# A change to a kernel

A Trainium2 kernel in raw Bass. Each change is traced through the code before it is run; then its result is given, and at the end why.

## The inputs

From the reference program:

~~~python
kernel_name = 'mk_conv_attn_hybrid_d2_conv_nhwc256_r4_418cd7'
~~~

The reference program's inputs, by name, type and shape:

~~~text
x: float32 [32, 56, 56, 64]
L0_conv_kernel: float32 [3, 3, 64, 64]
L1_attn_Wk: float32 [64, 64]
L1_attn_bk: float32 [64]
L1_attn_Wq: float32 [64, 64]
L1_attn_bq: float32 [64]
L1_attn_Wv: float32 [64, 64]
L1_attn_bv: float32 [64]
L1_attn_Wr: float32 [64, 64]
L1_attn_br: float32 [64]
L1_ffn_Wg: float32 [64, 8]
L1_ffn_bg: float32 [8]
L1_ffn_W1: float32 [8, 64, 256]
L1_ffn_b1: float32 [8, 256]
L1_ffn_W2: float32 [8, 256, 64]
L1_ffn_b2: float32 [8, 64]
~~~

## The kernel

This version passes the check below. Parts that the changes do not touch are left out, as marked.

~~~python
from contextlib import ExitStack
import concourse.bass as bass
from concourse import mybir
F32 = mybir.dt.float32
I32 = mybir.dt.int32
U32 = mybir.dt.uint32
ALU = mybir.AluOpType
ACT = mybir.ActivationFunctionType
AX = mybir.AxisListType
IMAGES, HW, C = 32, 56, 64
PAIRS = IMAGES // 2
TOKENS = HW * HW
ALL = IMAGES * TOKENS
J = TOKENS // 64
NB = 7
JB = J // NB
BL = JB * 64
ROWS = HW // NB
TQ, TR = 112, 28
LC = 112
CH = BL // LC
NCH = NB * CH
PADW, PADH = HW + 2, HW + 1
E, HID = 8, 256
EPS = 1e-5
CONV_EPS = 0.001
GROUPS = 64 // 8
NEG = -3.0e38
CLASSES = E * (E - 1) // 2
BLK = 512
BT = BLK // 128
RW = 132
COL_X, COL_W, COL_ID = C, 2 * C, 2 * C + 2
NOWHERE = 0xFFFFFF
OPENED = -(-2 * TOKENS // BLK)
NO_BLOCK = CLASSES + OPENED * PAIRS
FIRST_TURN = 5
PER_TURN = 12
BLOCKS = ALL // BLK + CLASSES
TURNS = PAIRS + 2
TAIL0 = PER_TURN * (TURNS - FIRST_TURN)
TAIL = BLOCKS - TAIL0
RING = 4
SLOTS = 256
assert SLOTS >= BLOCKS + 2
assert PER_TURN % RING == 0 and TAIL % RING == 0
EARLY, QUEUED = 7, 2
def guaranteed(pairs):
    return -((CLASSES * (BLK - 1) - pairs * 2 * TOKENS) // BLK)
for turn_ in range(FIRST_TURN, TURNS):
    taken = PER_TURN * (turn_ - FIRST_TURN)
    assert guaranteed(turn_ - 2) >= taken + EARLY + 2
    assert guaranteed(turn_ - 1) >= taken + PER_TURN + 2
GUESS = float(0x5f3759df - 0x400000 + 0x40000000)
SPAN = 688.6
BATCHES = tuple((b,) for b in range(NB))
GROUPS_OF_ROWS = tuple((i, k) for i in range(2) for k in range(NB))
HALVES = tuple((b, half) for b in range(NB) for half in range(2))
STEPS = (
    ("clear", ((),), 0, dict(sp=(67, 1.07))),
    ("tx", GROUPS_OF_ROWS, 0, dict(pe=(36.9, 8.85), act=(32.1, 9.13))),
    ("raw_free", ((0, 0), (0, 1), (1, 0), (1, 1)), 0, dict(sp=(96.1, 35.39))),
    ("stats", tuple((i, k) for i in range(2) for k in range(4)), 0, dict(dve=(100.4, 16.45))),
    ("gs", ((),), 0, dict(pe=(221.7, 2.77), act=(342.5, 0), dve=(225.9, 0.14))),
    ("gs_end", ((),), 0, dict(dve=(233, 0.31))),
    ("norm", tuple((r,) for r in range(4)), 0, dict(act=(243.8, 8.07))),
    ("cv", BATCHES, 0, dict(pe=(281.6, 44.75), act=(286.1, 45.1))),
    ("tok", ((),), 1, dict(sp=(-86.6, 3.41))),
    ("yt", BATCHES, 1, dict(pe=(-27.6, 11.23), dve=(-2.5, 7.52))),
    ("ln_m", tuple((0, b) for b in range(NB)), 1, dict(dve=(6.2, 9.32))),
    ("ln_x", tuple((0, b) for b in range(NB)), 1, dict(dve=(125.6, 5.25))),
    ("ln_sq", tuple((0, b) for b in range(NB)), 1, dict(act=(100.4, 7.91))),
    ("ln_v", tuple((0, b) for b in range(NB)), 1, dict(dve=(132.5, 5.02))),
    ("ln_r", ((0,),), 1, dict(dve=(171.4, 3.5))),
    ("ln_c", tuple((0, b) for b in range(NB)), 1, dict(dve=(180.2, 12.78))),
    ("k", BATCHES, 1, dict(pe=(195.5, 13.03), dve=(203.1, 11.31))),
    ("qv", HALVES, 1, dict(pe=(198.2, 6.22), act=(200.3, 5.88), dve=(203.8, 5.97))),
    ("qs", BATCHES, 1, dict(dve=(210.7, 11.81))),
    ("kmax", ((),), 1, dict(dve=(275.1, 0.89))),
    ("exp", ((0,), (1,)), 1, dict(act=(278.5, 3.99))),
# ... lines 81 to 110 left out
BLOCK_STEPS = (("b_h0", dict(pe=0, act=0.08)), ("b_ev", dict(act=0.08)), ("b_h1", dict(pe=0.39, act=0.41)),
               ("b_xt", dict(pe=0.25, act=0.32)), ("b_y0", dict(pe=0.45)), ("b_yt", dict(pe=0.52, dve=0.57)),
               ("b_ld", dict(sp=0.54)), ("b_y1", dict(pe=0.66)), ("b_sc", dict(pool=0.77)))
BLOCK_KINDS = tuple(name for name, _ in BLOCK_STEPS)
BLOCK_AT = (0, 72.2, 153.9, 213.5, 267.4, 301.6, 388.6, 413.3, 448.8, 522.3, 538, 653.6, 688.6)
# ... lines 116 to 118 left out
        for name, at in BLOCK_STEPS:
            if engine in at:
                steps.append((BLOCK_AT[i] + at[engine] * (BLOCK_AT[i + 1] - BLOCK_AT[i]), len(steps), name, (i,), 0))
    for name, args, behind, at in STEPS:
# ... lines 123 to 129 left out
def tail_steps(engine):
    return [name for _, name in sorted((at[engine], name) for name, at in BLOCK_STEPS if engine in at)]
PROGRAMS = {engine: program(engine) for engine in ("pe", "act", "dve", "pool", "sp")}
PRE_KINDS = ("tx", "gs", "cv", "yt", "k", "qv", "qb", "kt", "cx", "m", "out", "xg", "lg", "rt", "qt")
FILLS = [(name,) + args for name, args, _ in PROGRAMS["pe"] if name in PRE_KINDS]
BEHIND = {(name,) + args: behind for name, args, behind in PROGRAMS["pe"] if name in PRE_KINDS}
LAST_FILL = ("qt", "end")
BANKS = 4
FULL = max(BEHIND.values())
TURN_FILLS = [[f for f in FILLS if 0 <= t - BEHIND[f] < PAIRS] for t in range(TURNS)]
TURN_FILLS[-1].append(LAST_FILL)
BEHIND[LAST_FILL] = TURNS - PAIRS
FILLS_BEFORE = [sum(len(f) for f in TURN_FILLS[:t]) for t in range(TURNS)]
assert FULL < FIRST_TURN and len(FILLS) % BANKS == 0, (len(FILLS), FILLS_BEFORE)
assert all(max(behind for _, _, behind in PROGRAMS[e]) <= TURNS - PAIRS for e in PROGRAMS)
GATE_A, ROUTE_A, GATE_B, ROUTE_B, ROUTE_C, ROUTE_D = 12, 8, 8, 9, 4, 6
QUEUE_A, QUEUE_B, LAST_A = 11, 1, 3
SORTED = GATE_A + ROUTE_A + GATE_B + ROUTE_B + ROUTE_C + ROUTE_D
NG = SORTED + QUEUE_A + QUEUE_B
GATE_AT = {"gate_a": 0, "route_a": GATE_A, "gate_b": GATE_A + ROUTE_A, "route_b": GATE_A + ROUTE_A + GATE_B,
           "route_c": SORTED - ROUTE_C - ROUTE_D, "route_d": SORTED - ROUTE_D, "queue_a": SORTED,
           "queue_b": NG - QUEUE_B, "last_a": NG, "last_q": NG + LAST_A, "last_b": NG + LAST_A + QUEUE_A}
GATE_LEN = {"gate_a": GATE_A, "route_a": ROUTE_A, "gate_b": GATE_B, "route_b": ROUTE_B, "route_c": ROUTE_C,
            "route_d": ROUTE_D, "queue_a": QUEUE_A, "queue_b": QUEUE_B, "last_a": LAST_A, "last_q": QUEUE_A,
            "last_b": QUEUE_B}
def build_program(nc, x, conv, Wk, bk, Wq, bq, Wv, bv, Wr, br, Wg, bg, W1, b1, W2, b2, out):
    ctx = ExitStack()
    with ctx:
        def sb(name, shape, dt=F32):
            return ctx.enter_context(nc.sbuf_tensor(name, shape, dt))
        def sem(name):
            return ctx.enter_context(nc.semaphore(name))
        rows = nc.dram_tensor("rows", ((NO_BLOCK + 1) * BLK, RW), F32)
        w1x = nc.dram_tensor("w1x", (E * C, HID + 1), F32)
        w2x = nc.dram_tensor("w2x", (E * 128, 2 * C + 2), F32)
        x_tok = sb("x_tok", [128, J, C])
        raw = sb("raw", [128, TR, 128])
        xpad = sb("xpad", [128, 2, PADH, PADW])
        QT = sb("QT", [128, NCH, 128])
        VT = sb("VT", [128, NCH, 128])
        KT = sb("KT", [128, 2, CH, 128])
# ... lines 171 to 180 left out
        R = sb("R", [128, J, RW])
# ... lines 182 to 184 left out
        Q = sb("Q", [128, 2, BL])
# ... lines 186 to 205 left out
        filler = sb("filler", [128, RW])
# ... lines 207 to 210 left out
        before = sb("before", [128, 128])
# ... lines 212 to 234 left out
        conv_raw = conv_y[:, 512:512 + 384].rearrange("p (w m) -> p w m", w=6)
        conv_abs = conv_y[:, 896:896 + 384].rearrange("p (w m) -> p w m", w=6)
        bv_mask = conv_y[:, 1280:1408]
        psum = ctx.enter_context(nc.psum_tensor("psum", [128, 8, 512], F32))
        HB0, PRE0, YB, TB = 0, 2, 6, 7
        def sems(names):
            return {name: sem(name) for name in names.split()}
        S = sems("weights_loaded consts_pool consts_dve weights_t tables_stored "
                 "x_loaded raw_loaded00 raw_loaded01 raw_loaded10 raw_loaded11 "
                 "pre_full0 pre_full1 pre_full2 pre_full3 pre_free0 pre_free1 pre_free2 pre_free3 "
                 "gn_dve norm_act mean_dve centred_dve var_dve rsqrt_dve normed_dve ln_act v_act qs_dve kmax_dve exp_act "
                 "qmul_pool ctx_dve "
                 "xn_act loading gate_dve ids_pool gate_act sorting cleared scattered0 scattered1 scattered2 scattered3 "
                 "scattered4 scattered5 scattered6 queue_end "
                 "rows_in0 rows_in1 rows_in2 rows_in3 w_in0 w_in1 w_in2 w_in3 "
                 "xt_full xt_free h_full h_ready y_full y_free yt_full yt_free o_ready o_step "
                 "o_begun o_stored0 o_stored1")
        PER = dict(x_loaded=16, raw_loaded00=32, raw_loaded01=32, raw_loaded10=32, raw_loaded11=32,
                   gn_dve=19, norm_act=4, mean_dve=2 * NB, centred_dve=2 * NB, var_dve=2 * NB, rsqrt_dve=24,
                   normed_dve=2 * NB, ln_act=2 * NB, v_act=2 * NB,
                   qs_dve=4 * NB, kmax_dve=2, exp_act=2, qmul_pool=NB, ctx_dve=1,
                   gate_dve=NG, cleared=16, xn_act=NB, ids_pool=1, gate_act=1)
        PER.update({f"scattered{b}": 16 * JB for b in range(NB)})
        def at(name, n, c):
            value = n * PER[name] + max(c, 0)
            return S[name], max(value, 0) if isinstance(value, int) else value
        def place(n, fill):
            turn = n + BEHIND[fill]
            if isinstance(turn, int):
                k = FILLS_BEFORE[turn] + TURN_FILLS[turn].index(fill)
                return k % BANKS, k // BANKS
            k = FILLS.index(fill) + FILLS_BEFORE[FULL] - FULL * len(FILLS)
            return k % BANKS, turn * (len(FILLS) // BANKS) + k // BANKS
        def bank_of(n, *fill):
            return psum[:, PRE0 + place(n, fill)[0], :]
        def filled(n, *fill):
            if isinstance(n, int) and n < 0:
                return S["pre_full0"], 0
            bank, before_ = place(n, fill)
            return S[f"pre_full{bank}"], before_ + 1
        def empty(n, *fill):
            bank, before_ = place(n, fill)
            return S[f"pre_free{bank}"], before_
        def emptied(n, *fill):
            if isinstance(n, int) and n < 0:
                return S["pre_free0"], 0
            bank, before_ = place(n, fill)
            return S[f"pre_free{bank}"], before_ + 1
        def drained(n, *fills, by=None):
            last = {}
            for fill in sorted(fills, key=lambda f: (BEHIND[f], FILLS.index(f))):
                bank, before_ = place(n, fill)
                last[bank] = before_ + 1
            return [(S[f"pre_free{bank}"], value) for bank, value in last.items()
                    if by is None or place(n, by)[0] != bank]
        def latest(kind, n, steps):
            last = {}
            for offset, fill in sorted(steps, key=lambda s: (s[0] + BEHIND[s[1]], FILLS.index(s[1]))):
                if not (isinstance(n, int) and n + offset < 0):
                    bank, before_ = place(n + offset, fill)
                    last[bank] = before_ + 1
            return [(S[f"{kind}{bank}"], value) for bank, value in last.items()]
        def all_filled(n, *steps):
            return latest("pre_full", n, steps)
        def all_drained(n, *steps):
            return latest("pre_free", n, steps)
        def pre_free(n, fill):
            return S[f"pre_free{place(n, fill)[0]}"]
        def all_scattered(eng, n):
            for b in range(NB):
                eng.wait_ge(*at(f"scattered{b}", n, 0))
        def block_at(q4, i):
            return q4 + i // RING, i % RING
        def blocks_done(name, block, per=1, more=0):
            q4, i = block
            value = q4 * (RING * per) + (i * per + more)
            return S[name], max(value, 0) if isinstance(value, int) else value
        def ring_done(name, block, ring, per):
            q4, i = block
            value = q4 * (RING // ring * per) + (i // ring + 1) * per
            return S[f"{name}{i % ring}"], max(value, 0) if isinstance(value, int) else value
        xp = x.rearrange("(n i) h w c -> n i (h w c)", i=2)
        out_rows = out.rearrange("n h w c -> (n h w) c")
        def turns(name, eng, pre, blk, begin, last, end):
            def turn(n, blocks):
                for step, args, behind in PROGRAMS[name]:
                    if step in BLOCK_KINDS:
                        if blocks:
                            blk(step, *block_at(turn_block(n), args[0]), n, args[0])
                    elif not isinstance(n, int) or 0 <= n - behind < PAIRS:
                        pre(n - behind, step, *args)
# ... lines 326 to 332 left out
            for n in range(PAIRS - 1, TURNS):
                turn(n, True)
            if last is not None:
                last()
            with eng.Fori(0, TAIL // RING) as m:
                for i in range(RING):
                    for step in tail_steps(name):
                        blk(step, m + TAIL0 // RING, i, None, i)
            end()
        LAST = block_at(BLOCKS // RING, -1)
        def turn_block(n):
            return (n - FIRST_TURN) * (PER_TURN // RING)
        block = ctx.enter_context(nc.Block())
        @block.sync
        def _(sp):
            def row(n):
                return n if isinstance(n, int) else bass.ds(n, 1)
            def pre(n, name, *a):
                if name == "clear":
                    if isinstance(n, int) and n == 0:
                        sp.wait_ge(S["consts_dve"], 1)
                        load_raw(0, 0, 0)
                        load_raw(0, 0, 1)
                        sp.wait_ge(S["consts_pool"], POOL_CONSTS)
                        load_tok(0)
                        clear(0, CLASSES)
                        clear(NO_BLOCK, 1)
                    clear(n * OPENED + CLASSES, OPENED)
                if name == "tok" and not (isinstance(n, int) and n == 0):
                    for free in all_drained(n, *((-1, ("out", b)) for b in range(NB - BANKS, NB))):
                        sp.wait_ge(*free)
                        sp.sem_inc(S["loading"], 1)
                    load_tok(n)
                if name == "raw_free":
                    i, part = a
                    if i == 0 or not isinstance(n, int) or n + 1 < PAIRS:
                        sp.wait_ge(*filled(n, "tx", i, 3 if part == 0 else 6))
                        sp.sem_inc(S["loading"], 1)
                        load_raw(n + i, 1 - i, part)
            def clear(first, blocks):
                if isinstance(first, int):
                    dst = rows[first * BLK:(first + blocks) * BLK, :]
                else:
                    dst = rows[bass.ds(first * BLK, blocks * BLK), :]
                sp.dma_start(dst.rearrange("(k p) w -> p k w", p=128),
                             filler[:, :].unsqueeze(1).to_broadcast([128, blocks * BT, RW])).then_inc(S["cleared"], 16)
            def load_raw(n, i, part):
                src = xp[row(n), i]
                if not isinstance(n, int):
                    src = src.rearrange("o m -> (o m)")
                r = slice(16 * part, min(16 * part + 16, TR))
                body = src.rearrange("(q r c) -> q r c", q=TQ, r=TR)
                loaded = S[f"raw_loaded{i}{part}"]
                sp.dma_start(raw[0:TQ, r, 64:128], body[:, r]).then_inc(loaded, 16)
                sp.dma_start(raw[2:TQ, r, 0:64], body[0:TQ - 2, r]).then_inc(loaded, 16)
            def load_tok(n):
                src = xp[row(n)]
                if not isinstance(n, int):
                    src = src.rearrange("o i m -> (o i) m")
                src = src.rearrange("i (p j c) -> (i p) j c", p=64, c=C)
                sp.dma_start(x_tok[:, :, :], src).then_inc(S["x_loaded"], 16)
            def load_block(q4, i):
                r = i
                k = q4 * RING + i
                one = slice(k, k + 1) if isinstance(k, int) else bass.ds(k, 1)
                first = sp.value_load(q_base[0:1, one], min_val=0, max_val=NO_BLOCK * BLK)
                src = rows[bass.ds(first, BLK), :].rearrange("(p t) w -> p t w", t=BT)
                sp.dma_start(xb[:, r, :, :], src).then_inc(S[f"rows_in{r}"], 16)
                for half in range(2):
                    e = sp.value_load(q_pair[half:half + 1, one], min_val=0, max_val=E - 1)
                    sp.dma_start(w1b[64 * half:64 * half + 64, r, :], w1x[bass.ds(e * C, C), :]) \
                        .then_inc(S[f"w_in{r}"], 16)
                    sp.dma_start(w2b[:, r, half, :], w2x[bass.ds(e * 128, 128), :]).then_inc(S[f"w_in{r}"], 16)
            def begin():
                sp.wait_ge(S["tables_stored"], 32)
                sp.wait_ge(*emptied(FIRST_TURN - 3, "qt"))
                all_scattered(sp, FIRST_TURN - 2)
                load_block(0, 0)
                load_block(0, 1)
            def blk(name, q4, i, n, slot):
                if name != "b_ld":
                    return
                if n is not None and slot in (0, EARLY):
                    for b in range(NB):
                        sp.wait_ge(*at(f"scattered{b}", n - 2 if slot == 0 else n - 1, 0))
                        sp.sem_inc(S["loading"], 1)
                if n is not None and slot == QUEUED:
                    sp.wait_ge(*emptied(n - 2, "qt"))
                    sp.sem_inc(S["loading"], 1)
                if isinstance(n, int) and n == TURNS - 1 and slot == PER_TURN - 1:
                    sp.wait_ge(S["queue_end"], 1)
                if not (isinstance(q4, int) and q4 == 0 and i < 2):
                    sp.wait_ge(*ring_done("o_stored", block_at(q4, i - 2), 2, 16 * BT))
                    sp.sem_inc(S["loading"], 1)
                load_block(*block_at(q4, i + 2))
            def end():
                sp.wait_ge(*ring_done("o_stored", block_at(*LAST), 2, 16 * BT))
                sp.wait_ge(*ring_done("o_stored", block_at(LAST[0], LAST[1] - 1), 2, 16 * BT))
                for r in (0, 1):
                    sp.wait_ge(S[f"rows_in{r}"], 16 * (BLOCKS // RING + 1))
                    sp.wait_ge(S[f"w_in{r}"], 64 * (BLOCKS // RING + 1))
            turns("sp", sp, pre, blk, begin, None, end)
        @block.gpsimd
        def _(pool):
            count = 0
            def const(ins):
                nonlocal count
                count += 1
                ins.then_inc(S["consts_pool"], 1)
                pool.wait_ge(S["consts_pool"], count)
            const(pool.memset(ident[:, :], 0.0))
            const(pool.affine_select(out=ident[:, :], in_=ident[:, :], compare_op=ALU.not_equal, fill=1.0,
# ... lines 445 to 474 left out
            def pre(n, name, *a):
                if name == "qn":
                    b = a[0]
                    pool.wait_ge(*at("qs_dve", n, 2 * NB + 2 * b + 2))
                    q = QT[0:LC, CH * b:CH * b + CH, :].rearrange("p c (g k) -> p (c g) k", k=GROUPS)
                    pool.tensor_tensor(q, q, q_sum[:, b % 2, :].unsqueeze(2).to_broadcast(
                        [LC, CH * 16, GROUPS]), ALU.mult).then_inc(S["qmul_pool"], 1)
                elif name == "ids":
                    all_scattered(pool, n)
                    ids = R[:, :, COL_ID].bitcast(I32)
                    pool.tensor_tensor(ids, ids, step_id[:, :].to_broadcast([128, J]), ALU.add) \
                        .then_inc(S["ids_pool"], 1)
                elif name == "sorted":
                    pool.wait_ge(*at("ids_pool", n, 1))
                    pool.wait_ge(*at("xn_act", n, NB))
                    pool.wait_ge(*at("gate_dve", n, SORTED))
                    pool.wait_ge(*at("cleared", n, 16 * 3))
                    pool.sem_inc(S["sorting"], 1)
                elif name == "sc":
                    j = a[0]
                    pool.indirect_dma_start(
                        rows[:, :], bass.IndirectOffsetOnAxis(ap=place_at[:, j:j + 1], axis=0), R[:, j, :], None) \
                        .then_inc(S[f"scattered{j // JB}"], 16)
            def scatter_out(q4, i):
                pool.wait_ge(*blocks_done("o_ready", (q4, i), 1, 1))
                pool.sem_inc(S["o_begun"], 1)
                for t in range(BT):
                    pool.indirect_dma_start(
                        out_rows, bass.IndirectOffsetOnAxis(ap=xb[:, i, t, COL_ID:COL_ID + 1].bitcast(U32), axis=0),
                        o_sb[:, i % 2, t, :], None, bounds_check=ALL - 1, oob_is_err=False) \
                        .then_inc(S[f"o_stored{i % 2}"], 16)
            def blk(name, q4, i, n, slot):
                if name == "b_sc" and not (isinstance(q4, int) and q4 == 0 and i == 0):
                    scatter_out(*block_at(q4, i - 1))
            turns("pool", pool, pre, blk, None, None, lambda: scatter_out(*LAST))
        @block.scalar
        def _(act):
            loads = 0
            def load(dst, src):
                nonlocal loads
                act.dma_start(dst, src, allow_slow_non_contiguous=True).then_inc(S["weights_loaded"], 16)
                loads += 1
            act.wait_ge(S["consts_dve"], 3)
            for i in range(2):
                h = slice(64 * i, 64 * i + 64)
# ... lines 520 to 536 left out
            def pre(n, name, *a):
# ... lines 538 to 540 left out
                    act.dma_start(w1x[:, :].rearrange("(e d) m -> d e m", e=E), w1_raw[0:C, :, :]) \
                        .then_inc(S["tables_stored"], 16)
                    act.dma_start(w2x[:, :].rearrange("(e p) m -> p e m", e=E), w2_raw[:, :, :]) \
                        .then_inc(S["tables_stored"], 16)
                if name == "ln_sq":
                    layer, b = a
                    k = NB * layer + b
                    act.wait_ge(*at("centred_dve", n, k + 1))
                    act.wait_ge(*at("var_dve", n, k))
                    js = slice(JB * b, JB * b + JB)
                    act.activation(ln_sq[:, :, :], xc[:, js, :] if layer == 0 else R[:, js, COL_X:COL_X + C], ACT.Square) \
                        .then_inc(S["ln_act"], 1)
                elif name == "norm":
                    act.wait_ge(*at("gn_dve", n, 19))
                    r = a[0]
                    for i in range(2):
                        scale, shift = gn[:, 14 + i:15 + i], gn[:, 16 + i:17 + i]
                        for h in ((slice(0, 128),) if r > 0 else (slice(64, 128), slice(0, 64))):
                            part = xpad[h, i, 14 * r + int(r == 0 and h.start == 0):14 * r + 14, 1:1 + HW]
                            ins = act.activation(part, part, ACT.Identity, bias=shift[h, :], scale=scale[h, :])
                    ins.then_inc(S["norm_act"], 1)
                elif name == "qv":
                    b, half = a
                    act.wait_ge(*filled(n, name, b, half))
                    part = bank_of(n, name, b, half)[0:LC, :].rearrange("p (c w m) -> p c w m", c=2, w=2)
                    c0 = CH * b + 2 * half
                    act.copy(VT[0:LC, c0:c0 + 2, :], part[:, :, 1, :]).then_inc(S["v_act"], 1)
                elif name == "kt":
                    b = a[0]
# ... lines 570 to 573 left out
                elif name == "gate_e":
                    act.wait_ge(*at("gate_dve", n, GATE_A))
                    act.activation(g[:, 5, :], g[:, 4, :], ACT.Exp).then_inc(S["gate_act"], 1)
                elif name == "tx":
                    i, grp = a
# ... lines 579 to 607 left out
                elif name == "xg":
                    b = a[0]
                    act.wait_ge(*at("normed_dve", n, NB + b + 1))
                    act.copy(R[:, JB * b:JB * b + JB, COL_X:COL_X + C], ln_x[:, b % 2, :, :]) \
                        .then_inc(S["xn_act"], 1)
                    act.wait_ge(*filled(n, name, b))
                    if b >= 2:
                        act.wait_ge(*filled(n, "lg", b - 2))
                    else:
                        act.wait_ge(*filled(n - 1, "lg", NB - 1))
                    act.copy(xgT[:, b % 2, 0:384], bank_of(n, name, b)[:, 0:384])
                    act.copy(xgT[0:64, b % 2, 384:512], bank_of(n, name, b)[0:64, 384:512]) \
                        .then_inc(pre_free(n, fill), 1)
            def gelu(q4, i, q):
                for e in range(2):
                    if e == 0:
                        act.wait_ge(*blocks_done("h_full", (q4, i), 2, q + 1))
                        act.wait_ge(*blocks_done("y_full", block_at(q4, i - 2), 1, 1))
                        act.wait_ge(*ring_done("w_in", (q4, i), RING, 64))
                    act.activation(h_sb[:, i % 2, e, q, :], psum[:, HB0 + e, :], ACT.Gelu,
                                   bias=w2b[:, i, e, 2 * C + q:2 * C + q + 1]).then_inc(S["h_ready"], 1)
            def evacuate(q4, i):
                act.wait_ge(*blocks_done("y_full", (q4, i), 1, 1))
                act.wait_ge(*blocks_done("yt_full", block_at(q4, i - 2), 1, 1))
                act.activation(y_sb[:, i % 2, :], psum[:, YB, :], ACT.Identity,
                               bias=w1b[:, i, HID:HID + 1]).then_inc(S["y_free"], 1)
            def turned(q4, i):
                act.wait_ge(*blocks_done("xt_full", (q4, i), 1, 1))
                act.wait_ge(*blocks_done("h_full", block_at(q4, i - 2), 2, 2))
                act.copy(xts[0:C, i % 2, :], psum[COL_X:COL_W, TB, :])
                act.copy(xts[C:128, i % 2, :], psum[COL_X:COL_W, TB, :]).then_inc(S["xt_free"], 1)
            def blk(name, q4, i, n, slot):
                if name in ("b_h0", "b_h1"):
                    gelu(q4, i, int(name[-1]))
                elif name == "b_ev" and not (isinstance(q4, int) and q4 == 0 and i == 0):
                    evacuate(*block_at(q4, i - 1))
                elif name == "b_xt":
                    turned(*block_at(q4, i + 1))
            turns("act", act, pre, blk, lambda: turned(0, 0), None, lambda: evacuate(*LAST))
        @block.tensor
        def _(pe):
            pe.wait_ge(S["consts_pool"], POOL_CONSTS)
            def prepare_weights():
                pe.wait_ge(S["weights_loaded"], 16 * WEIGHT_LOADS)
                for w in range(4):
                    ins = pe.transpose(psum[:, 0, 128 * w:128 * w + 128], w_raw[:, w, :], ident[:, :])
                ins.then_inc(S["weights_t"], 1)
                pe.wait_ge(S["consts_dve"], DVE_CONSTS - 1)
                pe.matmul(psum[:, 0, 0:128], bv_mask, WT4[:, 3, :], start=True, stop=True).then_inc(S["weights_t"], 1)
                pe.wait_ge(S["consts_dve"], DVE_CONSTS)
            def pre(n, name, *a):
                if name not in PRE_KINDS:
# ... lines 660 to 664 left out
                if name == "tx":
                    i, grp = a
                    if grp in (0, 4):
                        pe.wait_ge(*at(f"raw_loaded{i}{grp // 4}", n, 32))
                    for r in range(4):
                        ins = pe.transpose(dst[:, TQ * r:TQ * r + TQ], raw[0:TQ, 4 * grp + r, :],
# ... lines 671 to 684 left out
                elif name == "yt":
                    b = a[0]
                    for free in drained(n, *(("cv", k) for k in range(NB - BANKS, NB)), by=(name,) + a):
                        pe.wait_ge(*free)
                    cols = conv_y[:, :].rearrange("k (p j) -> k j p", j=J)
                    for j in range(JB):
# ... lines 691 to 719 left out
                elif name == "cx":
                    b = a[0]
                    for free in drained(n, ("kt", b), by=(name,) + a):
                        pe.wait_ge(*free)
                    for c in range(CH):
                        ins = pe.matmul(dst[:, 0:128], VT[0:LC, CH * b + c, :], KT[0:LC, b % 2, c, :],
# ... lines 726 to 729 left out
                elif name == "out":
                    b = a[0]
                    for free in drained(n, ("m",), ("qb", b), by=(name,) + a):
                        pe.wait_ge(*free)
                    ins = pe.matmul(dst[:, 0:BL], mix[:, :], Q[:, b % 2, :], start=True, stop=True)
                elif name == "xg":
# ... lines 736 to 741 left out
                elif name == "lg":
                    b = a[0]
                    for free in drained(n, ("xg", b), by=(name,) + a):
                        pe.wait_ge(*free)
                    for m in range(4):
                        k, o = (128 if m < 3 else 64), 2 * E * m
                        ins = pe.matmul(dst[:, o:o + k // C * E], xgT[0:k, b % 2, 128 * m:128 * m + 128],
                                        Wg2[0:k, 0:k // C, :].rearrange("p a e -> p (a e)"), start=True, stop=True)
                elif name == "rt":
                    pe.wait_ge(*at("gate_dve", n, GATE_A + ROUTE_A))
                    ins = pe.matmul(dst[:, 0:CLASSES], (ones if a[0] == 0 else before)[:, :], cnt[:, :],
                                    start=True, stop=True)
                elif name == "qt":
                    pe.wait_ge(*at("gate_dve", n, GATE_AT["last_b" if a else "queue_b"]))
                    for half in range(2):
                        o = 128 * half
# ... lines 758 to 761 left out
            def hidden(q4, i, q):
                if q == 0:
                    pe.wait_ge(*ring_done("w_in", (q4, i), RING, 64))
                    pe.wait_ge(*blocks_done("xt_free", (q4, i), 1, 1))
                pe.wait_ge(*blocks_done("h_ready", (q4, i), 4, 2 * q))
                for e in range(2):
                    h = slice(64 * e, 64 * e + 64)
                    ins = pe.matmul(psum[:, HB0 + e, :], w1b[h, i, 128 * q:128 * q + 128], xts[h, i % 2, :],
                                    start=True, stop=True)
                ins.then_inc(S["h_full"], 1)
            def outputs(q4, i, q):
                pe.wait_ge(*blocks_done("h_ready", (q4, i), 4, 2 * q + 2))
                if q == 0:
                    pe.wait_ge(*blocks_done("y_free", block_at(q4, i - 1), 1, 1))
                for e in range(2):
                    ins = pe.matmul(psum[64 * e:64 * e + 64, YB, :], w2b[:, i, e, C * q:C * q + C],
                                    h_sb[:, i % 2, e, q, :], start=(q == 0), stop=(q == 1))
                if q == 1:
                    ins.then_inc(S["y_full"], 1)
            def turn_in(q4, i):
                pe.wait_ge(*ring_done("rows_in", (q4, i), RING, 16))
                pe.wait_ge(*blocks_done("yt_free", block_at(q4, i - 3), 1, 1))
                for t in range(BT):
                    ins = pe.transpose(psum[:, TB, 128 * t:128 * t + 128], xb[:, i, t, 0:COL_W], ident[:, :])
                ins.then_inc(S["xt_full"], 1)
            def turn_out(q4, i, last=False):
                pe.wait_ge(*blocks_done("y_free", (q4, i), 1, 1))
                pe.wait_ge(*blocks_done("xt_free", (q4, i), 1, 3))
                for t in range(BT):
                    ins = pe.transpose(psum[:, TB, 128 * t:128 * t + 128], y_sb[:, i % 2, 128 * t:128 * t + 128],
                                       ident[:, :])
                ins.then_inc(S["yt_full"], 1)
            def blk(name, q4, i, n, slot):
                if name in ("b_h0", "b_h1"):
                    hidden(q4, i, int(name[-1]))
                elif name in ("b_y0", "b_y1"):
                    outputs(q4, i, int(name[-1]))
                elif name == "b_xt":
                    turn_in(*block_at(q4, i + 1))
                elif name == "b_yt" and not (isinstance(q4, int) and q4 == 0 and i == 0):
                    turn_out(*block_at(q4, i - 1))
            def end():
                q4, i = LAST
                pe.wait_ge(*blocks_done("y_free", LAST, 1, 1))
                pe.wait_ge(*blocks_done("yt_free", block_at(q4, i - 1), 1, 1))
                pe.wait_ge(*blocks_done("xt_free", LAST, 1, 2))
                for t in range(BT):
                    ins = pe.transpose(psum[:, TB, 128 * t:128 * t + 128], y_sb[:, i % 2, 128 * t:128 * t + 128],
                                       ident[:, :])
                ins.then_inc(S["yt_full"], 1)
            def finish_queue():
                pre(PAIRS - 1, "qt", "end")
            turns("pe", pe, pre, blk, lambda: turn_in(0, 0), finish_queue, end)
        @block.vector
        def _(dve):
            count = 0
            def const(ins, hold=True):
                nonlocal count
                count += 1
                ins.then_inc(S["consts_dve"], 1)
                if hold:
                    dve.wait_ge(S["consts_dve"], count)
            const(dve.memset(raw[:, :, :], 0.0))
            const(dve.memset(conv_y[:, 0:512 + 384], 0.0))
# ... lines 826 to 832 left out
            const(dve.memset(pair_row[:, :, :], 0.0))
            dve.wait_ge(S["consts_pool"], POOL_CONSTS)
            const(dve.tensor_copy(cls[:, 0, :], class_row[:, :]))
            for k in range(1, E):
# ... lines 837 to 857 left out
            def rsqrt(done, v, y, t):
                done(dve.tensor_scalar(y.bitcast(I32), v.bitcast(I32), 1, None, ALU.logical_shift_right))
                done(dve.tensor_scalar(y.bitcast(I32), y.bitcast(I32), -1.0, GUESS, ALU.mult, ALU.add))
                for _ in range(3):
                    done(dve.tensor_tensor(t, y, y, ALU.mult))
                    done(dve.tensor_tensor(t, t, v, ALU.mult))
                    done(dve.scalar_tensor_tensor(y, t, 1.5, y, ALU.add, ALU.mult))
            def ln(n, name, layer, b=0):
# ... lines 866 to 870 left out
                if name == "ln_m":
                    for free in drained(n, ("yt", b) if layer == 0 else ("out", b)):
                        dve.wait_ge(*free)
                    dve.tensor_reduce(sums[:, js], src, AX.X, ALU.add).then_inc(S["mean_dve"], 1)
                elif name == "ln_x":
# ... lines 876 to 883 left out
                    def done(ins):
                        nonlocal steps
                        steps += 1
                        ins.then_inc(S["rsqrt_dve"], 1)
                        dve.wait_ge(*at("rsqrt_dve", n, steps))
# ... lines 889 to 891 left out
                else:
                    if layer == 0:
                        normed = centred
                    else:
                        normed = ln_x[:, b % 2, :, :]
                        if b < 2:
                            dve.wait_ge(*filled(n - 1, "xg", NB - 1))
                            dve.wait_ge(*at("xn_act", n, 0))
                        else:
                            dve.wait_ge(*filled(n, "xg", b - 2))
                            dve.wait_ge(*at("xn_act", n, b - 1))
                    dve.tensor_tensor(normed, centred, rstd[:, js].unsqueeze(2).to_broadcast([128, JB, C]), ALU.mult) \
                        .then_inc(S["normed_dve"], 1)
            def gate(n, name):
                steps = GATE_AT[name]
                last = name.startswith("last")
                def done(ins):
                    nonlocal steps
                    steps += 1
                    ins.then_inc(S["gate_dve"], 1)
                    dve.wait_ge(*at("gate_dve", n, steps))
                def each(k):
                    return g[:, k, :].unsqueeze(2).to_broadcast([128, J, E])
# ... lines 915 to 920 left out
                def per_token(v):
                    return v.unsqueeze(2).to_broadcast([128, CLASSES, J])
                def per_slot(v):
                    return v.unsqueeze(1).to_broadcast([128, 2, CLASSES])
                if name == "gate_a":
                    dve.wait_ge(*filled(n, "qb", NB - 1))
                    for free in drained(n, *(("lg", b) for b in range(NB))):
                        dve.wait_ge(*free)
                    done(dve.tensor_reduce(g[:, 0, :], logits, AX.X, ALU.max))
                    done(dve.tensor_tensor(t, logits, each(0), ALU.is_equal))
# ... lines 931 to 951 left out
                elif name == "gate_b":
                    dve.wait_ge(*at("gate_act", n, 1))
                    done(dve.tensor_scalar(g[:, 6, :], g[:, 5, :], 1.0, None, ALU.add))
                    done(dve.reciprocal(g[:, 7, :], g[:, 6, :]))
# ... lines 956 to 961 left out
                elif name == "route_b":
                    dve.wait_ge(*filled(n, "rt", 0))
                    dve.tensor_tensor(level_now, level, bank_of(n, "rt", 0)[:, 0:CLASSES], ALU.add) \
                        .then_inc(pre_free(n, ("rt", 0)), 1)
                    done(dve.scalar_tensor_tensor(adj, block, float(BLK), level, ALU.mult, ALU.add))
                    dve.wait_ge(*filled(n, "rt", 1))
                    dve.tensor_tensor(adj, adj, bank_of(n, "rt", 1)[:, 0:CLASSES], ALU.add) \
                        .then_inc(pre_free(n, ("rt", 1)), 1)
# ... lines 970 to 1012 left out
                elif name in ("queue_b", "last_b"):
                    fill = ("qt", "end") if last else ("qt",)
                    dve.wait_ge(*filled(n, *fill))
                    src = bank_of(n, *fill)
                    if last:
# ... lines 1018 to 1028 left out
            def pre(n, name, *a):
# ... lines 1030 to 1038 left out
                if name == "stats":
                    i, k = a
                    for free in drained(n, *(("tx", i, grp) for grp in range(NB))):
                        dve.wait_ge(*free)
                    if k < 3:
                        for r in range(3 * k, min(3 * k + 3, NB)):
# ... lines 1045 to 1054 left out
                elif name == "gs":
                    dve.wait_ge(*filled(n, name, *a))
                    dve.tensor_copy(gn[:, 4:12], bank_of(n, name)[:, 0:8]) \
                        .then_inc(pre_free(n, fill), 1)
# ... lines 1059 to 1064 left out
                    def done(ins):
                        nonlocal steps
                        steps += 1
                        ins.then_inc(S["gn_dve"], 1)
                        dve.wait_ge(*at("gn_dve", n, steps))
# ... lines 1070 to 1172 left out
            def blk(name, q4, i, n, slot):
                if name == "b_yt" and not (isinstance(q4, int) and q4 == 0 and i == 0):
                    combine(*block_at(q4, i - 1))
            def finish_queue():
                for name in ("last_a", "last_q", "last_b"):
                    gate(PAIRS - 1, name)
            turns("dve", dve, pre, blk, None, finish_queue, lambda: combine(*LAST))
WEIGHT_LOADS = 2 * 10 + 2 + 2 + 4
POOL_CONSTS = 2 + 3 + 10 + 2 + 4 + 2 + 2
DVE_CONSTS = 3 + E + 6 + 3 * (E - 1) + 3 + 6 + 3
_INS = ['x', 'L0_conv_kernel', 'L1_attn_Wk', 'L1_attn_bk', 'L1_attn_Wq', 'L1_attn_bq', 'L1_attn_Wv', 'L1_attn_bv',
        'L1_attn_Wr', 'L1_attn_br', 'L1_ffn_Wg', 'L1_ffn_bg', 'L1_ffn_W1', 'L1_ffn_b1', 'L1_ffn_W2', 'L1_ffn_b2']
def kernel(**inputs):
# ... lines 1186 to 1191 left out
    for name in _INS:
        a = np.ascontiguousarray(inputs[name])
        arrays[f"in_{name}"] = a
        args.append(nc.dram_tensor(f"in_{name}", a.shape, mb.dt.from_np(a.dtype), kind="ExternalInput").ap())
    args.append(nc.dram_tensor("out_0", (IMAGES, HW, HW, C), mb.dt.float32, kind="ExternalOutput").ap())
# ... lines 1197 to 1200 left out
~~~

## The check

Each version is built for the chip and then run in the instruction-level simulator with its race detector on. The run must end, and the outputs must be finite and agree with the reference within bounds. A version can fail by a data race, a semaphore race, a deadlock, NaN or inf, wrong values, a read of memory that it has not written, or a refusal by the build. The simulator fills memory that was never written with NaN and refuses most reads of bytes that still belong to an earlier tile. The race detector takes semaphore waits and drains, with what follows from them, as order. Queue order serves between TensorE's matmuls and transposes, except in the row-tile case below; on another engine it does not order a compute instruction's write after an earlier compute instruction's read, whatever the distance. It also counts as data races, when nothing orders them, two engines on one PSUM bank and 32-partition quadrant, reads included; two matmuls from different row tiles of one tiling mode into one bank and quadrant; and two Pool instructions in which different Q7 cores both read or both write the same 16 partitions, the cores being counted from each operand's start partition. A wait on an engine's compute instruction covers its earlier compute instructions. Most reads of SBUF or PSUM bytes last written under another tensor's name are refused, padding included.

## Change 1, to the kernel above

~~~diff
--- before.py
+++ after.py
@@ -57,15 +57,15 @@
 GROUPS_OF_ROWS = tuple((i, k) for i in range(2) for k in range(NB))
 HALVES = tuple((b, half) for b in range(NB) for half in range(2))
 STEPS = (
-    ("clear", ((),), 0, dict(sp=(67, 1.07))),
+    ("clear", ((),), 0, dict(act=(67, 1.07))),
     ("tx", GROUPS_OF_ROWS, 0, dict(pe=(36.9, 8.85), act=(32.1, 9.13))),
-    ("raw_free", ((0, 0), (0, 1), (1, 0), (1, 1)), 0, dict(sp=(96.1, 35.39))),
+    ("raw_free", ((0, 0), (0, 1), (1, 0), (1, 1)), 0, dict(act=(64, 30))),
     ("stats", tuple((i, k) for i in range(2) for k in range(4)), 0, dict(dve=(100.4, 16.45))),
     ("gs", ((),), 0, dict(pe=(221.7, 2.77), act=(342.5, 0), dve=(225.9, 0.14))),
     ("gs_end", ((),), 0, dict(dve=(233, 0.31))),
     ("norm", tuple((r,) for r in range(4)), 0, dict(act=(243.8, 8.07))),
     ("cv", BATCHES, 0, dict(pe=(281.6, 44.75), act=(286.1, 45.1))),
-    ("tok", ((),), 1, dict(sp=(-86.6, 3.41))),
+    ("tok", ((),), 1, dict(act=(-86.6, 3.41))),
     ("yt", BATCHES, 1, dict(pe=(-27.6, 11.23), dve=(-2.5, 7.52))),
     ("ln_m", tuple((0, b) for b in range(NB)), 1, dict(dve=(6.2, 9.32))),
     ("ln_x", tuple((0, b) for b in range(NB)), 1, dict(dve=(125.6, 5.25))),
@@ -342,55 +342,42 @@
         LAST = block_at(BLOCKS // RING, -1)
         def turn_block(n):
             return (n - FIRST_TURN) * (PER_TURN // RING)
+        def row(n):
+            return n if isinstance(n, int) else bass.ds(n, 1)
+        def clear(eng, first, blocks):
+            if isinstance(first, int):
+                dst = rows[first * BLK:(first + blocks) * BLK, :]
+            else:
+                dst = rows[bass.ds(first * BLK, blocks * BLK), :]
+            eng.dma_start(dst.rearrange("(k p) w -> p k w", p=128),
+                          filler[:, :].unsqueeze(1).to_broadcast([128, blocks * BT, RW])).then_inc(S["cleared"], 16)
+        def load_raw(eng, n, i, part):
+            src = xp[row(n), i]
+            if not isinstance(n, int):
+                src = src.rearrange("o m -> (o m)")
+            r = slice(16 * part, min(16 * part + 16, TR))
+            body = src.rearrange("(q r c) -> q r c", q=TQ, r=TR)
+            loaded = S[f"raw_loaded{i}{part}"]
+            eng.dma_start(raw[0:TQ, r, 64:128], body[:, r]).then_inc(loaded, 16)
+            eng.dma_start(raw[2:TQ, r, 0:64], body[0:TQ - 2, r]).then_inc(loaded, 16)
+        def load_tok(eng, n):
+            src = xp[row(n)]
+            if not isinstance(n, int):
+                src = src.rearrange("o i m -> (o i) m")
+            src = src.rearrange("i (p j c) -> (i p) j c", p=64, c=C)
+            eng.dma_start(x_tok[:, :, :], src).then_inc(S["x_loaded"], 16)
         block = ctx.enter_context(nc.Block())
         @block.sync
         def _(sp):
-            def row(n):
-                return n if isinstance(n, int) else bass.ds(n, 1)
+            sp.wait_ge(S["consts_dve"], 1)
+            load_raw(sp, 0, 0, 0)
+            load_raw(sp, 0, 0, 1)
+            sp.wait_ge(S["consts_pool"], POOL_CONSTS)
+            load_tok(sp, 0)
+            clear(sp, 0, CLASSES)
+            clear(sp, NO_BLOCK, 1)
             def pre(n, name, *a):
-                if name == "clear":
-                    if isinstance(n, int) and n == 0:
-                        sp.wait_ge(S["consts_dve"], 1)
-                        load_raw(0, 0, 0)
-                        load_raw(0, 0, 1)
-                        sp.wait_ge(S["consts_pool"], POOL_CONSTS)
-                        load_tok(0)
-                        clear(0, CLASSES)
-                        clear(NO_BLOCK, 1)
-                    clear(n * OPENED + CLASSES, OPENED)
-                if name == "tok" and not (isinstance(n, int) and n == 0):
-                    for free in all_drained(n, *((-1, ("out", b)) for b in range(NB - BANKS, NB))):
-                        sp.wait_ge(*free)
-                        sp.sem_inc(S["loading"], 1)
-                    load_tok(n)
-                if name == "raw_free":
-                    i, part = a
-                    if i == 0 or not isinstance(n, int) or n + 1 < PAIRS:
-                        sp.wait_ge(*filled(n, "tx", i, 3 if part == 0 else 6))
-                        sp.sem_inc(S["loading"], 1)
-                        load_raw(n + i, 1 - i, part)
-            def clear(first, blocks):
-                if isinstance(first, int):
-                    dst = rows[first * BLK:(first + blocks) * BLK, :]
-                else:
-                    dst = rows[bass.ds(first * BLK, blocks * BLK), :]
-                sp.dma_start(dst.rearrange("(k p) w -> p k w", p=128),
-                             filler[:, :].unsqueeze(1).to_broadcast([128, blocks * BT, RW])).then_inc(S["cleared"], 16)
-            def load_raw(n, i, part):
-                src = xp[row(n), i]
-                if not isinstance(n, int):
-                    src = src.rearrange("o m -> (o m)")
-                r = slice(16 * part, min(16 * part + 16, TR))
-                body = src.rearrange("(q r c) -> q r c", q=TQ, r=TR)
-                loaded = S[f"raw_loaded{i}{part}"]
-                sp.dma_start(raw[0:TQ, r, 64:128], body[:, r]).then_inc(loaded, 16)
-                sp.dma_start(raw[2:TQ, r, 0:64], body[0:TQ - 2, r]).then_inc(loaded, 16)
-            def load_tok(n):
-                src = xp[row(n)]
-                if not isinstance(n, int):
-                    src = src.rearrange("o i m -> (o i) m")
-                src = src.rearrange("i (p j c) -> (i p) j c", p=64, c=C)
-                sp.dma_start(x_tok[:, :, :], src).then_inc(S["x_loaded"], 16)
+                pass
             def load_block(q4, i):
                 r = i
                 k = q4 * RING + i
@@ -550,6 +537,21 @@
                     js = slice(JB * b, JB * b + JB)
                     act.activation(ln_sq[:, :, :], xc[:, js, :] if layer == 0 else R[:, js, COL_X:COL_X + C], ACT.Square) \
                         .then_inc(S["ln_act"], 1)
+                elif name == "clear":
+                    if isinstance(n, int) and n == 0:
+                        act.wait_ge(S["consts_pool"], POOL_CONSTS)
+                    clear(act, n * OPENED + CLASSES, OPENED)
+                elif name == "tok" and not (isinstance(n, int) and n == 0):
+                    for free in all_drained(n, *((-1, ("out", b)) for b in range(NB - BANKS, NB))):
+                        act.wait_ge(*free)
+                        act.sem_inc(S["loading"], 1)
+                    load_tok(act, n)
+                elif name == "raw_free":
+                    i, part = a
+                    if i == 0 or not isinstance(n, int) or n + 1 < PAIRS:
+                        act.wait_ge(*filled(n, "tx", i, 3 if part == 0 else 6))
+                        act.sem_inc(S["loading"], 1)
+                        load_raw(act, n + i, 1 - i, part)
                 elif name == "norm":
                     act.wait_ge(*at("gn_dve", n, 19))
                     r = a[0]
~~~

### Trace

1. The diff, hunk by hunk.
 - STEPS: `clear`, `raw_free` and `tok` move from sp to act. `raw_free` goes from (96.1, 35.39) to (64, 30); the other two keep their times.
 - Shared helpers: `row`, `clear`, `load_raw` and `load_tok` take `eng`. They touch `rows`, `filler`, `raw`, `x_tok`, and the semaphores `cleared`, `raw_loaded*` and `x_loaded`.
 - sync: a prologue issues `load_raw(sp, 0, 0, 0/1)`, `load_tok(sp, 0)`, `clear(sp, 0, CLASSES)` and `clear(sp, NO_BLOCK, 1)`. Its `pre` becomes `pass`.
 - scalar `pre`: three new branches issue the remaining loads and clears. `loading` is now incremented by both SP and ACT.

2. Are the moved operands legal? These are plain fp32 copies between DRAM and SBUF. The Trainium skill's DMA page puts plain DMAs on either SP or ACT, both hardware generated, so no cast or PSUM operand forces another queue. Shapes are unchanged: `raw[0:TQ, r, 64:128]` has 112 partitions, and `filler` is still broadcast over `blocks * BT`. Nothing here is refused.

3. Can ACT block on its own later work in `raw_free`? The ACT `tx` steps lie at 32.1 + 9.13k. Fill (0,3) is k=3 at 59.5 and `raw_free(0,0)` is at 64. Fill (0,6) is k=6 at 86.9, and `raw_free(0,1)` is at 94. Fill (1,3) is k=10 at 123.4, against 124. Fill (1,6) is k=13 at 150.8, against 154. Each `filled(n, "tx", ...)` follows the ACT step for that fill. In the other direction, `tx(1,0)` is k=7 at 96.0, after the load at 64, and `tx(1,4)` is k=11 at 132.5, after the load at 94. For image 0 of the next pair the loads are issued at 124 and 154, before that turn's `tx`. No cycle appears; the new times look chosen for this.

4. Is `raw` overwritten while TensorE reads it? Part 0 is rows 0..15, read by groups 0..3 (`raw[0:TQ, 4 * grp + r, :]`), and the load waits for fill (i,3). Part 1 is rows 16..27, groups 4..6, and waits for fill (i,6). The order is the same as before, on another queue.

5. Can `raw_loaded00` be met by mixed increments? SP adds 32 for pair 0; PE waits for 32 before `tx(0,0)`. ACT's next increment of it comes from `load_raw(act, 1, 0, 0)` at `raw_free(1,0)`, after `filled(0, "tx", 1, 3)`. PE reached that fill only after its wait for 32, so both SP increments have landed. Semaphores 10 and 11 are incremented by ACT alone. 01 closes as 00 does.

6. Can `x_loaded` be mixed? `load_tok(sp, 0)` adds 16. ACT's `load_tok(act, 1)` waits for the `out` drains of pair 0, which descend from that pair's `yt`, norm and attention. The exact reader of `x_tok` is partly left out, but a pair's `out` chain lies past the point where its tokens are used in the printed step list. No fault is shown. The `tok` step's place among ACT's steps comes from `program`, partly left out; no cycle is shown there.

7. Is `filler` written before ACT reads it? At n=0 ACT has `act.wait_ge(S["consts_pool"], POOL_CONSTS)` before the clear; later clears follow it on the same engine. The Pool constants do not wait on ACT in the printed lines. The prologue on SP has its own wait. That closes the read.

8. Does the double use of `loading` matter? Both engines do `sem_inc(S["loading"], 1)`, but no printed line waits on it, so no wait can be met by the wrong increment.

9. What does `cleared` count now? The reader is Pool: `pool.wait_ge(*at("cleared", n, 16 * 3))`, with PER 16, hence 48 for n=0, 64 for n=1, 288 for n=15. Before, all increments came from SP's queue in the order (0, CLASSES), (NO_BLOCK, 1), clear 0, clear 1 and so on. Now the first two are from SP and clears 0, 1, 2, ... are from ACT.
 Must 48 consist of the two SP clears and ACT's clear 0?

10. Following ACT: clear 0 waits only for `consts_pool`. Clear 1, in the next turn, has no wait of its own; ACT's steps in between wait on `tx`, `gn_dve`, conv fills and the like, which descend from `raw` loads and constants. No printed step other than Pool's `sorted` waits on `cleared`, and nothing else reports SP's two clears complete. `sorted(0)` needs `gate_dve` at SORTED = 12+8+8+9+4+6 = 47 and `xn_act` at 7, which come from the attention and gate of pair 0. ACT therefore issues clear 1 without waiting for `sorted(0)`; attention for pair 0 is already one turn behind its convolution.
 So one admissible count is ACT clear 0 = 16, ACT clear 1 = 32, SP `(0, CLASSES)` = 48, with `(NO_BLOCK, 1)` still in flight. Another leaves the CLASSES clear unfinished.

11. Could queue behaviour order them? The Trainium skill's DMA page says that completion is not FIFO even per issuing engine, and that DMAs in flight sharing one semaphore can let a wait pass early by filling the count. Here two queues feed one counter, so not even issue order relates SP's two clears to ACT's clear 1. The earlier single queue at least gave one issue sequence. Pool's `rows` scatter relies on this wait for the initial blocks, so an early pass also leaves a clear unordered with a scatter.

12. Weighing. The `raw_free` waits, the `raw` overwrites and the `filler` read close. `cleared` does not: the wait for 48 can be satisfied by increments from two unordered queues. That is a semaphore race first, with a possible DRAM race on `rows` behind it. In practice SP's clears end early, so values would most likely be right; the remaining doubt is how strictly the detector judges the shared counter. The forecast is a semaphore race on `cleared`.

Verdict before the run: it fails with a semaphore race (chance of passing: 27 in 100).

### Result

The version failed with a semaphore race.

~~~text
SemaphoreRace: Pool (I-4771) waits for semaphore $138 cleared >= 48, which can be met by SP (I-59) (incremented it to 16), SP (I-60) (incremented it to 32), Activation (I-7183) (incremented it to 48) and also by Activation (I-7183) (incremented it to 48), Activation (I-7260) (incremented it to 64), Activation (I-7499) (incremented it to 80): on hardware the wait may pass after either.
~~~

## Trying a fix

Step 10 found this fault. Pool I-4771 waits for `cleared` at 48; SP I-59 and I-60 are its two initial clears, Activation I-7183, I-7260 and I-7499 clears 0, 1 and 2. The repair must put both SP increments before every Activation increment.

~~~diff
--- before.py
+++ after.py
@@ -541,4 +541,5 @@
                     if isinstance(n, int) and n == 0:
                         act.wait_ge(S["consts_pool"], POOL_CONSTS)
+                        act.wait_ge(S["cleared"], 32)
                     clear(act, n * OPENED + CLASSES, OPENED)
                 elif name == "tok" and not (isinstance(n, int) and n == 0):
~~~

Only SP can supply the first 32, so both initial clears are complete before ACT issues clear 0, and 48 needs clear 0. Clears 1 and 2 then follow clear 0 on one queue, the arrangement that passed on SP. SP's prologue waits only for constants, so no cycle appears in printed lines. The remaining risk is a fault hidden behind the first, most likely ACT stalling at `tok`, whose place rests on left-out lines. Chance of passing: 77 in 100.

The patched version passed the check.

The pass confirms step 10's fault and that the new wait closes it under the check; the patched version was not run on a chip. The patch cures the fault: clear 0 and all later ACT clears now follow both SP clears. It gives up their overlap with clear 0, and holds ACT's later steps too. The try's sentence that the repair must put both SP increments before every Activation increment is too strict: the wait for 48 counts clear 0, so it is enough that clear 1 and the later ones are ordered after the SP increments and clear 0, or after Pool's wait. Issuing the two initial clears from ACT as well is another place to mend, and was not tried. The feared stall at `tok` was a guess at left-out lines and did not occur.

## Why change 1 failed

Among equal increments such as these clears', one that a wait does not count is safe only if it is ordered after the wait or after the increments that the wait counted; ACT's later clears were ordered after neither. Before the change, one SP queue issued every clear in sequence, and that version passed the check.

On a chip a scatter could precede an unfinished clear of its rows; how likely is not run. The DMA page denies FIFO completion within one issuing engine, so queue order alone does not order the increments of the original SP queue's clears, or of ACT's later clears in the patched version.

The trace in hindsight. Steps 9 to 11 decided it. One detail of step 1 is false: `row` does not take `eng`, it is `def row(n)`; nothing rests on it. Step 10 chose two ACT clears and one SP clear as the early count; the message names three ACT clears, and the mechanism is the same. That ACT issues ahead of `sorted` rested partly on left-out ACT steps; the message's three ACT increments confirm it. Step 6 and the Pool constants in step 7 also leaned on left-out lines. Step 12's doubt about how strict the detector is on a shared counter is settled. Its possible race on `rows` is ordered in the patched version, for SP's clears, by `act.wait_ge(S["cleared"], 32)` before clear 0 and by Pool's wait for 48, which then needs clear 0.

To carry over. When some of the DMAs that count on one semaphore move to another issuing queue, look for an increment that a wait does not count and that is ordered neither after the wait nor after the increments that it counts; it may fill the count alone with others of its queue or mixed with the other queue's. Where there is one, the second queue can, for example, wait for the first queue's total before it adds its own, or each queue's group can have its own semaphore and wait.
